# Attention software pipeline re-laid on one per-batch slot timeline, with some pieces split and some waits moved

A Trainium2 kernel in raw Bass, reviewed for correctness before it was run.

## The reference

~~~python
import numpy as np
import jax
import jax.numpy as jnp
def _softmax(x, axis=-1):
    return jax.nn.softmax(x, axis=axis)
def _gelu(x):
    return jax.nn.gelu(x, approximate=True)
def _silu(x):
    return jax.nn.silu(x)
def _sigmoid(x):
    return jax.nn.sigmoid(x)
def _layernorm(x, axis=-1, eps=1e-05):
    m = jnp.mean(x, axis=axis, keepdims=True)
    v = jnp.var(x, axis=axis, keepdims=True)
    return (x - m) / jnp.sqrt(v + eps)
def _scatter_add(tgt, idx, src, axis=0):
    return tgt.at[idx].add(src)
def _segment_sum(src, seg, n):
    return jax.ops.segment_sum(src, seg, n)
kernel_name = 'mk_hybrid_d1_jaxref_r8_c53c1b'
def setup_inputs(seed: int=0):
    np.random.seed(seed)
    _w = jnp.asarray
    def _L0_attn_a_setup():
        import jax, jax.numpy as jnp
        import numpy as np
        EMBED = 128
        HEADS = 16
        HEAD_DIM = EMBED // HEADS
        key = jax.random.key(seed)
        k1, k2, k3, k4, k5 = jax.random.split(key, 5)
        B, S = (2, 256)
        scale = 1.0 / np.sqrt(EMBED)
        return {'input_tensor': jax.random.normal(k1, (B, S, EMBED), dtype=jnp.float32), 'qkv_weight': jax.random.normal(k2, (3 * EMBED, EMBED), dtype=jnp.float32) * scale, 'qkv_bias': jax.random.normal(k3, (3 * EMBED,), dtype=jnp.float32) * 0.02, 'out_weight': jax.random.normal(k4, (EMBED, EMBED), dtype=jnp.float32) * scale, 'out_bias': jax.random.normal(k5, (EMBED,), dtype=jnp.float32) * 0.02}
    _L0_attn_a_in = _L0_attn_a_setup()
    def _L0_attn_b_setup():
        import jax, jax.numpy as jnp
        import numpy as np
        D = 128
        H = 16
        DH = D // H
        B, N = (4, 128)
        key = jax.random.key(seed)
        k0, k1, k2 = jax.random.split(key, 3)
        x = jax.random.normal(k0, (B, N, D), jnp.float32)
        Wkqv = jax.random.normal(k1, (H, D, 2 * D + DH), jnp.float32) * 0.02
        bkqv = jnp.zeros((H, 2 * D + DH), jnp.float32)
        Wp = jax.random.normal(k2, (D, D), jnp.float32) * 0.02
        bp = jnp.zeros((D,), jnp.float32)
        return {'x': x, 'Wkqv': Wkqv, 'bkqv': bkqv, 'Wp': Wp, 'bp': bp}
    _L0_attn_b_in = _L0_attn_b_setup()
    def _L0_ffn_setup():
        import jax, jax.numpy as jnp
        import numpy as np
        TOP_K = 2
        NUM_EXPERTS = 8
        B, T, H, F = (4, 256, 128, 512)
        key = jax.random.key(seed)
        ks = jax.random.split(key, 6)
        s_in = 1.0 / np.sqrt(H)
        s_ff = 1.0 / np.sqrt(F)
        return {'x': jax.random.normal(ks[0], (B, T, H), dtype=jnp.float32), 'router_w': jax.random.normal(ks[1], (NUM_EXPERTS, H), dtype=jnp.float32) * s_in, 'router_b': jax.random.normal(ks[2], (NUM_EXPERTS,), dtype=jnp.float32) * 0.01, 'gate_w': jax.random.normal(ks[3], (NUM_EXPERTS, F, H), dtype=jnp.float32) * s_in, 'up_w': jax.random.normal(ks[4], (NUM_EXPERTS, F, H), dtype=jnp.float32) * s_in, 'down_w': jax.random.normal(ks[5], (NUM_EXPERTS, H, F), dtype=jnp.float32) * s_ff}
    _L0_ffn_in = _L0_ffn_setup()
    _d = {'L0_attn_a_input_tensor': _L0_attn_a_in['input_tensor'], 'L0_attn_a_qkv_weight': _L0_attn_a_in['qkv_weight'], 'L0_attn_a_qkv_bias': _L0_attn_a_in['qkv_bias'], 'L0_attn_a_out_weight': _L0_attn_a_in['out_weight'], 'L0_attn_a_out_bias': _L0_attn_a_in['out_bias'], 'L0_attn_b_Wkqv': _L0_attn_b_in['Wkqv'], 'L0_attn_b_bkqv': _L0_attn_b_in['bkqv'], 'L0_attn_b_Wp': _L0_attn_b_in['Wp'], 'L0_attn_b_bp': _L0_attn_b_in['bp'], 'L0_ffn_router_w': _L0_ffn_in['router_w'], 'L0_ffn_router_b': _L0_ffn_in['router_b'], 'L0_ffn_gate_w': _L0_ffn_in['gate_w'], 'L0_ffn_up_w': _L0_ffn_in['up_w'], 'L0_ffn_down_w': _L0_ffn_in['down_w']}
    _x0 = _d['L0_attn_a_input_tensor']
    _d['L0_attn_a_input_tensor'] = jax.random.normal(jax.random.fold_in(jax.random.key(seed), 1), (8, 256, 128), dtype=_x0.dtype)
    del _x0
    return _d
def reference(L0_attn_a_input_tensor, L0_attn_a_qkv_weight, L0_attn_a_qkv_bias, L0_attn_a_out_weight, L0_attn_a_out_bias, L0_attn_b_Wkqv, L0_attn_b_bkqv, L0_attn_b_Wp, L0_attn_b_bp, L0_ffn_router_w, L0_ffn_router_b, L0_ffn_gate_w, L0_ffn_up_w, L0_ffn_down_w):
    def _L0_attn_a_ref(input_tensor, qkv_weight, qkv_bias, out_weight, out_bias):
        import jax, jax.numpy as jnp
        import numpy as np
        EMBED = 128
        HEADS = 16
        HEAD_DIM = EMBED // HEADS
        B, S, D = input_tensor.shape
        qkv = jnp.einsum('bsd,ed->bse', input_tensor, qkv_weight) + qkv_bias
        q, k, v = jnp.split(qkv, 3, axis=-1)
        def to_heads(t):
            return t.reshape(B, S, HEADS, HEAD_DIM).transpose(0, 2, 1, 3)
        q, k, v = (to_heads(q), to_heads(k), to_heads(v))
        scores = jnp.einsum('bhqd,bhkd->bhqk', q, k) / jnp.sqrt(jnp.float32(HEAD_DIM))
        probs = jax.nn.softmax(scores, axis=-1)
        attn = jnp.einsum('bhqk,bhkd->bhqd', probs, v)
        attn = attn.transpose(0, 2, 1, 3).reshape(B, S, D)
        out = jnp.einsum('bsd,ed->bse', attn, out_weight) + out_bias
        return out
    def _L0_attn_b_ref(x, Wkqv, bkqv, Wp, bp):
        import jax, jax.numpy as jnp
        import numpy as np
        D = 128
        H = 16
        DH = D // H
        B, N = (4, 128)
        Bm, Nm, Dm = x.shape
        y = jnp.einsum('bnd,hde->bhne', x, Wkqv) + bkqv[None, :, None, :]
        k = y[..., :Dm]
        q = y[..., Dm:2 * Dm]
        v = y[..., 2 * Dm:]
        A = jnp.einsum('bhnd,bhmd->bhnm', q, k) / jnp.sqrt(jnp.float32(Dm))
        mask = jnp.tril(jnp.ones((Nm, Nm), dtype=bool))
        A = jnp.where(mask[None, None], A, -jnp.inf)
        A = jax.nn.softmax(A, axis=-1)
        sa = jnp.einsum('bhnm,bhmd->bnhd', A, v).reshape(Bm, Nm, Dm)
        return sa @ Wp + bp
    def _L0_ffn_ref(x, router_w, router_b, gate_w, up_w, down_w):
        import jax, jax.numpy as jnp
        import numpy as np
        TOP_K = 2
        NUM_EXPERTS = 8
        B, T, H, F = (4, 256, 128, 512)
        logits = jnp.einsum('bth,eh->bte', x, router_w) + router_b
        topv, topi = jax.lax.top_k(logits, TOP_K)
        gates = jax.nn.softmax(topv, axis=-1)
        def body(acc, inputs):
            e, gw, uw, dw = inputs
            w = jnp.sum(gates * (topi == e), axis=-1)
            h = jax.nn.silu(jnp.einsum('bth,fh->btf', x, gw)) * jnp.einsum('bth,fh->btf', x, uw)
            y = jnp.einsum('btf,hf->bth', h, dw)
            return (acc + y * w[..., None], None)
        init = jnp.zeros_like(x)
        xs = (jnp.arange(NUM_EXPERTS), gate_w, up_w, down_w)
        out, _ = jax.lax.scan(body, init, xs)
        return out
    x = L0_attn_a_input_tensor
    x = x + _L0_attn_a_ref(_layernorm(x, axis=-1), L0_attn_a_qkv_weight, L0_attn_a_qkv_bias, L0_attn_a_out_weight, L0_attn_a_out_bias)
    x = x + _L0_ffn_ref(_layernorm(x, axis=-1), L0_ffn_router_w, L0_ffn_router_b, L0_ffn_gate_w, L0_ffn_up_w, L0_ffn_down_w)
    x = x + _L0_attn_b_ref(_layernorm(x, axis=-1), L0_attn_b_Wkqv, L0_attn_b_bkqv, L0_attn_b_Wp, L0_attn_b_bp)
    x = x + _L0_ffn_ref(_layernorm(x, axis=-1), L0_ffn_router_w, L0_ffn_router_b, L0_ffn_gate_w, L0_ffn_up_w, L0_ffn_down_w)
    return x
_drawn_inputs = setup_inputs
def setup_inputs(seed=0):
    import zlib
    import numpy as np
    out = dict(_drawn_inputs(seed))
    spreads = {'L0_attn_b_bkqv': (0.0, 0.1), 'L0_attn_b_bp': (0.0, 0.1)}
    factors = {}
    for name, (base, spread) in spreads.items():
        noise = np.random.default_rng([zlib.crc32(name.encode()), seed]).standard_normal(out[name].shape)
        drawn = base * np.exp(spread * noise) if base else spread * noise
        out[name] = jnp.asarray(drawn.astype(out[name].dtype))
    for name, factor in factors.items():
        out[name] = (out[name] * factor).astype(out[name].dtype)
    return out
~~~

## The kernel before

This version passed the check below.

Parts that the change does not touch are left out, as marked.

~~~python
from contextlib import ExitStack
import concourse.bass as bass
from concourse import mybir
ALU = mybir.AluOpType
ACT = mybir.ActivationFunctionType
AX_X = mybir.AxisListType.X
F32 = mybir.dt.float32
F32R = mybir.dt.float32r
BF16 = mybir.dt.bfloat16
I32 = mybir.dt.int32
U32 = mybir.dt.uint32
P = 128
BATCH, SEQ, D = 8, 256, 128
TOKENS = BATCH * SEQ
TILES = TOKENS // P
CH = SEQ // P
HEADS, DH = 16, 8
GROUPS = 4
QUAD = 32
VCOLS = 16
EXPERTS, TOPK, FF = 8, 2, 512
FCH = FF // P
SLOT_TILES = TILES * TOPK + EXPERTS
RING = 4
LN_EPS = 1e-5
MASKED = -1.0e30
# ... lines 27 to 32 left out
CONST, CONST_COLS = columns(dict(ident=P, ones=P, head=HEADS, group=GROUPS))
MOE_CONST, MOE_COLS = columns(dict(rank=EXPERTS, full=TILES, upto=EXPERTS * EXPERTS, tile_no=SLOT_TILES, row_no=P,
                                   part_no=1, digit=SLOT_TILES, pair_no=TOPK * TILES, pad_row=SLOT_TILES))
def behind(eng, sem, value):
    if isinstance(value, int) and value <= 0:
        return
    eng.wait_ge(sem, value)
def layer_norm_stats(nc, sem, x_res, mean_var, stats, rstd, work):
    moments, std_in, std_out = sem("moments"), sem("std_in"), sem("std_out")
    with nc.Block() as block:
        @block.vector
        def _(dve):
# ... lines 45 to 51 left out
            dve.wait_ge(moments, 2 * TILES)
            dve.tensor_scalar(rstd, mean_var[:, :, 1], LN_EPS, None, ALU.add).then_inc(std_in, 1)
            dve.wait_ge(std_out, 1)
            dve.reciprocal(rstd, rstd)
# ... lines 56 to 68 left out
def attention(nc, kept, causal, x_res, mean_var, rstd, stats, cst, ident, ident_bf, causal_bf, weights, split_w=None):
    scale = float((D if causal else DH) ** -0.5)
    UNITS = HEADS // 2 if causal else 4
    with ExitStack() as ctx:
        tag = "c" if causal else "a"
        def sb(name, shape, dt):
            return ctx.enter_context(nc.sbuf_tensor(f"{tag}_{name}", shape, dt))
        def sem(name):
            return kept.enter_context(nc.semaphore(f"{tag}_{name}"))
        WCOLS = HEADS * P if causal else 2 * GROUPS * 3 * QUAD
        w_hi = sb("w_hi", [P, WCOLS], F32R)
        w_lo = sb("w_lo", [P, WCOLS], F32R)
        V_COLS = P + HEADS if causal else P
# ... lines 82 to 91 left out
        if causal:
            with (nc.sbuf_tensor("c_wqT", [P, HEADS, P], F32) as wqT, nc.sbuf_tensor("c_wkT", [P, HEADS, P], F32) as wkT,
                  nc.sbuf_tensor("c_bq", [P, HEADS], F32) as bq, nc.sbuf_tensor("c_bk", [P, HEADS], F32) as bk,
                  nc.sbuf_tensor("c_bqk", [P, HEADS], F32) as bqk,
                  nc.psum_tensor("c_ps_m", [P, HEADS * P], F32) as ps_m, nc.psum_tensor("c_ps_c", [P, 512], F32) as ps_c):
# ... lines 97 to 128 left out
        else:
            with nc.sbuf_tensor("a_wqk", [P, WCOLS], F32) as wqk:
                def load_all(sp):
                    load(sp)
                    sp.dma_start(wqk[:, :], weights["wqk"]).then_inc(loaded, 16)
                    sp.dma_start(bias[:, 0:2 * GROUPS], weights["bqk"]).then_inc(loaded, 16)
                    gate_w, up_w, big, (gate_in, up_in, down_in), down_w = split_w
                    for w, w_in in ((gate_w, gate_in), (up_w, up_in)):
# ... lines 137 to 148 left out
        TWO = range(2)
        xn = sb("xn", [P, CH, P], F32)
        x_hi = [sb(f"x_hi{p}", [P, SEQ], F32R) for p in TWO]
        x_lo = [sb(f"x_lo{p}", [P, SEQ], F32R) for p in TWO]
        v_st = [sb(f"v_st{p}", [P, CH, HEADS, VCOLS], F32) for p in TWO]
        row_max = [sb(f"row_max{p}", [P, HEADS, CH], F32) for p in TWO]
        shift = [sb(f"shift{p}", [P, HEADS, CH], F32) for p in TWO]
        o_all = [sb(f"o_all{p}", [P, GROUPS, SEQ], F32) for p in TWO]
        r_inv = sb("r_inv", [P, HEADS], F32)
        att = sb("att", [P, HEADS, DH], F32)
        att_t = sb("att_t", [P, P], F32)
        ST_COLS = SEQ + P if causal else 2 * SEQ
        probs = sb("probs", [P, 8, ST_COLS], F32)
        if causal:
            t_hi = [sb(f"t_hi{p}", [P, HEADS, SEQ], F32R) for p in TWO]
            t_lo = [sb(f"t_lo{p}", [P, HEADS, SEQ], F32R) for p in TWO]
            neg_max = sb("neg_max", [HEADS, SEQ], F32R)
            u_row = [sb(f"u_row{p}", [P, CH, HEADS], F32) for p in TWO]
            pick = sb("pick", [HEADS, HEADS], F32R)
            m_row = sb("m_row", [P, HEADS, CH], F32)
        else:
            q_st = [sb(f"q_st{p}", [P, GROUPS, SEQ], F32R) for p in TWO]
            k_all = sb("k_all", [P, GROUPS, SEQ], F32)
            k_st = [sb(f"k_st{p}", [P, HEADS, SEQ], F32R) for p in TWO]
        def bank(name, n=1):
            return ctx.enter_context(nc.psum_tensor(f"{tag}_{name}", [P, 512 * n], F32))
# ... lines 175 to 179 left out
        consts_set = sem("consts_set")
        xn_ready, xt_done, xhi_ready, xlo_ready = sem("xn_ready"), sem("xt_done"), sem("xhi_ready"), sem("xlo_ready")
        v_done, v_ready, bias_added = sem("v_done"), sem("v_ready"), sem("bias_added")
        proj_done, proj_hi, proj_lo = sem("proj_done"), sem("proj_hi"), sem("proj_lo")
        s_done, max_done, shift_ready, shift_t_done, shift_set = (
            sem("s_done"), sem("max_done"), sem("shift_ready"), sem("shift_t_done"), sem("shift_set"))
        st_done, exp_done, o_done, o_kept = sem("st_done"), sem("exp_done"), sem("o_done"), sem("o_kept")
        ot_done, rinv_done, att_done, att_t_done, att_t_kept, out_done, res_done = (
            sem("ot_done"), sem("rinv_done"), sem("att_done"), sem("att_t_done"), sem("att_t_kept"),
            sem("out_done"), sem("res_done"))
        if causal:
            m_done, cut_begun, cut_done = sem("m_done"), sem("cut_begun"), sem("cut_done")
        else:
            k_spread, split_hi, split_lo = sem("k_spread"), sem("split_hi"), sem("split_lo")
        probs_ready = cut_done if causal else exp_done
        N_CONST = 6 if causal else 9
        SLOTS = 22
        UNIT_SLOT, SPREAD_SLOT, ST_SLOT, S_SLOT, AV_SLOT = 2, 3, 3, 6, 8
        END_SLOTS = {7: (0, 0), 9: (0, 1), 11: (0, 2), 13: (1, 0), 15: (1, 1), 17: (1, 2)}
        SPLIT_SLOTS = {10: 0, 16: 1}
        def pipeline(pieces, Fori):
            def step(i, parity, head, middle, tail):
                for s in range(SLOTS):
                    if head and s == 0:
                        pieces["norm"](i, parity)
                    if middle and s == 1:
                        pieces["shift"](i - 1, 1 - parity)
                    if head and s == 1:
                        pieces["v"](i, parity)
                    if head and 0 <= s - UNIT_SLOT < UNITS:
                        pieces["project"](i, parity, s - UNIT_SLOT)
                    if middle and 0 <= s - ST_SLOT < HEADS:
                        pieces["shifted"](i - 1, 1 - parity, s - ST_SLOT)
                    if head and not causal and 0 <= s - SPREAD_SLOT < HEADS // 2:
                        for h in range(2 * (s - SPREAD_SLOT), 2 * (s - SPREAD_SLOT) + 2):
                            pieces["spread_k"](i, parity, h)
                    if head and 0 <= s - S_SLOT < HEADS:
                        pieces["scores"](i, parity, s - S_SLOT)
                    if middle and s >= AV_SLOT and (s - AV_SLOT) % 4 == 0 and (s - AV_SLOT) // 4 < GROUPS:
                        pieces["values"](i - 1, 1 - parity, (s - AV_SLOT) // 4)
                    if tail and s in END_SLOTS:
                        pieces["end"](i - 2, parity, *END_SLOTS[s], i if head else None)
                    if head and not causal and s in SPLIT_SLOTS:
                        pieces["split"](i, SPLIT_SLOTS[s])
            step(0, 0, True, False, False)
            step(1, 1, True, True, False)
            with Fori(0, BATCH // 2 - 1) as pair:
                step(2 * pair + 2, 0, True, True, True)
                step(2 * pair + 3, 1, True, True, True)
            step(BATCH, 0, False, True, True)
            step(BATCH + 1, 1, False, False, True)
        def nothing(*_):
            pass
        with nc.Block() as block:
            @block.gpsimd
            def _(pool):
                for p in TWO:
                    pool.memset(v_st[p][:, :, :, DH:DH + 1], 1.0).then_inc(consts_set, 1)
                    pool.memset(v_st[p][:, :, :, DH + 1:VCOLS], 0.0).then_inc(consts_set, 1)
                def norm(b, p):
                    pool.wait_ge(xn_ready, b + 1)
                    for c in range(CH):
                        pool.tensor_tensor(x_res[:, b * CH + c, :], x_res[:, b * CH + c, :], bo[:, :],
                                           ALU.add).then_inc(bias_added, 1)
                def spread_k(b, p, h):
                    behind(pool, st_done, HEADS * (b - 1))
                    pool.wait_ge(proj_lo, b * UNITS + h // 8 + 1)
                    mask = cst("group")[0:3 * QUAD, h % 4:h % 4 + 1].to_broadcast([3 * QUAD, SEQ])
                    pool.tensor_tensor(k_st[p][0:3 * QUAD, h, :], k_all[0:3 * QUAD, h // 4, :], mask, ALU.mult
                                       ).then_inc(k_spread, 1)
                def split(i, n):
                    pool.wait_ge(split_hi, 2 * i + n + 1)
                    hi, lo = split_w[n]
                    pool.tensor_tensor(lo[:, i, :], lo[:, i, :].bitcast(F32), hi[:, i, :].bitcast(F32),
                                       ALU.subtract).then_inc(split_lo, 1)
                def shifted(b, p, h):
                    if causal:
                        pool.wait_ge(exp_done, HEADS * b + h + 1)
                        pool.sem_inc(cut_begun, 1)
                        slot, at = (h - h % 2) % 8, (0, SEQ)[h % 2]
                        diag = probs[:, slot:slot + 2, at:at + P]
                        pool.affine_select(out=diag, in_=diag, compare_op=ALU.is_ge, fill=0.0, base=0,
                                           pattern=[[0, 2], [1, P]], channel_multiplier=-1).then_inc(cut_done, 1)
                pipeline(dict(norm=norm, v=nothing, project=nothing, spread_k=spread_k, scores=nothing, split=split,
                              shifted=shifted, values=nothing, end=nothing, shift=nothing), pool.Fori)
            @block.scalar
            def _(act):
                def norm(b, p):
                    act.wait_ge(xt_done, b + 1)
                    behind(act, st_done, HEADS * (b - 1))
                    act.copy(x_hi[p][:, :], ps_p[1][:, 0:SEQ]).then_inc(xhi_ready, 1)
                def project(b, p, u):
                    act.wait_ge(proj_done, b * UNITS + u + 1)
                    if not causal and u < 2:
                        behind(act, k_spread, HEADS * b)
                    for r in range(2):
                        src = ps_p[u % 2][:, r * SEQ:(r + 1) * SEQ]
                        if causal:
                            h = 2 * u + r
                            dst, n, col = t_hi[p][:, h, :], P, h
                        elif u < 2:
                            dst, n, col = k_all[0:3 * QUAD, 2 * u + r, :].bitcast(F32R), 3 * QUAD, GROUPS + 2 * u + r
                        else:
                            dst, n, col = q_st[p][0:3 * QUAD, 2 * (u - 2) + r, :], 3 * QUAD, 2 * (u - 2) + r
                        last = act.activation(dst, src[0:n, :], ACT.Identity, bias=bias[0:n, col:col + 1])
                    last.then_inc(proj_hi, 1)
                def shifted(b, p, h):
                    n = HEADS * b + h
                    act.wait_ge(st_done, n + 1)
                    behind(act, o_done, GROUPS * b + h // 4 - 1)
                    if causal:
                        slot, width = (h - h % 2) % 8, (SEQ, P)[h % 2]
                        at = (0, SEQ)[h % 2]
                        act.activation(probs[:, slot:slot + 2, at:at + width],
                                       ps_st[h % 2][:, 0:2 * width].rearrange("p (n q) -> p n q", q=width),
                                       ACT.Exp, scale=scale).then_inc(exp_done, 1)
                    else:
                        act.activation(probs[:, h % 8, :], ps_st[h % 2][:, 0:ST_COLS], ACT.Exp, scale=scale
                                       ).then_inc(exp_done, 1)
                def shift_(b, p):
                    if not causal:
                        act.wait_ge(shift_set, 2 * b + 1)
                        for g in range(2, GROUPS):
                            last = act.copy(q_st[p][3 * QUAD:3 * QUAD + HEADS, g, :], ps_o[0:HEADS, 0:SEQ])
                        last.then_inc(shift_set, 1)
                def split(i, n):
                    hi, lo = split_w[n]
                    act.wait_ge(split_w[2], 3 * 16)
                    act.copy(hi[:, i, :], lo[:, i, :].bitcast(F32)).then_inc(split_hi, 1)
                def values(b, p, g):
                    act.wait_ge(o_done, GROUPS * b + g + 1)
                    act.copy(o_all[p][:, g, :], ps_o[:, 0:SEQ]).then_inc(o_kept, 1)
                def end(b, p, c, part, _):
                    if part == 1:
                        act.wait_ge(att_t_done, CH * b + c + 1)
                        act.copy(att_t[:, :], ps_x[:, 0:P]).then_inc(att_t_kept, 1)
                pipeline(dict(norm=norm, v=nothing, project=project, spread_k=nothing, scores=nothing, split=split,
                              shifted=shifted, values=values, end=end, shift=shift_), act.Fori)
            @block.vector
            def _(dve):
                dve.memset(ps_o[:, :], 0.0).then_inc(consts_set, 1)
                if causal:
                    dve.tensor_copy(pick[:, :], ident[0:HEADS, 0:HEADS]).then_inc(consts_set, 1)
                else:
                    for p in TWO:
                        dve.memset(q_st[p][3 * QUAD:P, :, :].bitcast(F32), 0.0).then_inc(consts_set, 1)
                        dve.tensor_copy(k_st[p][3 * QUAD:P, :, :],
                                        cst("head")[3 * QUAD:P, :].unsqueeze(2).to_broadcast([QUAD, HEADS, SEQ])
                                        ).then_inc(consts_set, 1)
                def norm(b, p):
                    behind(dve, xt_done, b)
                    for c in range(CH):
                        t = b * CH + c
                        mean = mean_var[:, t:t + 1, 0] if isinstance(t, int) else mean_var[:, bass.ds(t, 1), 0]
                        scl = rstd[:, t:t + 1] if isinstance(t, int) else rstd[:, bass.ds(t, 1)]
                        last = dve.tensor_scalar(xn[:, c, :], x_res[:, t, :], mean, scl, ALU.subtract, ALU.mult)
                    last.then_inc(xn_ready, 1)
                    dve.wait_ge(xhi_ready, b + 1)
                    dve.tensor_tensor(x_lo[p][:, :], ps_p[1][:, 0:SEQ], x_hi[p][:, :].bitcast(F32),
                                      ALU.subtract).then_inc(xlo_ready, 1)
                def v(b, p):
                    dve.wait_ge(v_done, b + 1)
                    for c in range(CH):
                        last = dve.tensor_tensor(v_st[p][:, c, :, 0:DH],
                                                 ps_x[:, c * V_COLS:c * V_COLS + P].rearrange("p (h d) -> p h d", d=DH),
                                                 bv[:, :].rearrange("p (h d) -> p h d", d=DH), ALU.add)
                    if causal:
                        for c in range(CH):
                            at = c * V_COLS + P
                            last = dve.tensor_tensor(u_row[p][:, c, :], ps_x[:, at:at + HEADS], u_bias[:, :], ALU.add)
                    last.then_inc(v_ready, 1)
                def project(b, p, u):
                    dve.wait_ge(proj_hi, b * UNITS + u + 1)
                    for r in range(2):
                        src = ps_p[u % 2][:, r * SEQ:(r + 1) * SEQ]
# ... lines 355 to 357 left out
                        elif u < 2:
                            a, z, col = 2 * QUAD, 3 * QUAD, GROUPS + 2 * u + r
                            hi = k_all[a:z, 2 * u + r, :].bitcast(F32R)
                            lo = hi
                        else:
                            a, z, col = QUAD, 2 * QUAD, 2 * (u - 2) + r
                            hi = q_st[p][a:z, 2 * (u - 2) + r, :]
# ... lines 365 to 367 left out
                    last.then_inc(proj_lo, 1)
                def scores(b, p, h):
                    dve.wait_ge(s_done, HEADS * b + h + 1)
                    if causal:
                        dve.tensor_reduce(row_max[p][:, h, 0:1], ps_s[h % 2][:, 0:P], AX_X, ALU.max)
                        dve.tensor_reduce(row_max[p][:, h, 1:2], ps_s[h % 2][:, P:P + SEQ], AX_X,
                                          ALU.max).then_inc(max_done, 1)
                    else:
                        dve.tensor_reduce(row_max[p][:, h, :], ps_s[h % 2][:, :].rearrange("p (c k) -> p c k", k=SEQ),
                                          AX_X, ALU.max).then_inc(max_done, 1)
                def shift_(b, p):
                    dve.wait_ge(max_done, HEADS * (b + 1))
                    if causal:
                        u = u_row[p][:, :, :].rearrange("p c h -> p h c")
                        dve.tensor_tensor(m_row[:, :, :], row_max[p][:, :, :], u, ALU.add).then_inc(m_done, 1)
                        dve.wait_ge(m_done, b + 1)
                        dve.tensor_tensor(shift[p][:, :, :], u, m_row[:, :, :], ALU.subtract).then_inc(shift_ready, 1)
                    else:
                        dve.tensor_scalar(shift[p][:, :, :], row_max[p][:, :, :], -1.0, None,
                                          ALU.mult).then_inc(shift_ready, 1)
                    dve.wait_ge(shift_t_done, b + 1)
                    if causal:
                        behind(dve, st_done, HEADS * b)
                        dve.tensor_copy(neg_max[:, :], ps_o[0:HEADS, 0:SEQ]).then_inc(shift_set, 1)
                    else:
                        for g in range(2):
                            last = dve.tensor_copy(q_st[p][3 * QUAD:3 * QUAD + HEADS, g, :], ps_o[0:HEADS, 0:SEQ])
                        last.then_inc(shift_set, 1)
                def end(b, p, c, part, _):
                    n = CH * b + c
                    if part == 0:
                        dve.wait_ge(ot_done, n + 1)
                        o = ps_x[:, :].rearrange("p (h r) -> p h r", r=QUAD)
                        dve.reciprocal(r_inv[:, :], o[:, :, DH]).then_inc(rinv_done, 1)
                        dve.wait_ge(rinv_done, n + 1)
                        dve.tensor_tensor(att[:, :, :], o[:, :, 0:DH],
                                          r_inv[:, :].unsqueeze(2).to_broadcast([P, HEADS, DH]), ALU.mult
                                          ).then_inc(att_done, 1)
                    if part == 2:
                        dve.wait_ge(out_done, n + 1)
                        dve.wait_ge(bias_added, n + 1)
                        dve.tensor_tensor(x_res[:, n, :], ps_x[:, 0:P], x_res[:, n, :], ALU.add).then_inc(res_done, 1)
                pipeline(dict(norm=norm, v=v, project=project, spread_k=nothing, scores=scores, split=nothing,
                              shifted=nothing, values=nothing, end=end, shift=shift_), dve.Fori)
            @block.tensor
            def _(pe):
                pe.wait_ge(consts_set, N_CONST)
                def three(out, hi_l, lo_l, hi_r, lo_r, first=True, last=True):
                    pe.matmul(out, hi_l, hi_r, start=first, stop=False)
                    pe.matmul(out, hi_l, lo_r, start=False, stop=False)
                    return pe.matmul(out, lo_l, hi_r, start=False, stop=last)
                def norm(b, p):
                    pe.wait_ge(xn_ready, b + 1)
                    behind(pe, proj_lo, UNITS * b)
                    for c in range(CH):
                        last = pe.transpose(ps_p[1][:, c * P:(c + 1) * P], xn[:, c, :], ident)
                    last.then_inc(xt_done, 1)
                def v(b, p):
                    pe.wait_ge(xlo_ready, b + 1)
                    for c in range(CH):
                        cols = slice(c * P, (c + 1) * P)
                        last = three(ps_x[:, c * V_COLS:(c + 1) * V_COLS], x_hi[p][:, cols], x_lo[p][:, cols],
                                     wv_hi[:, :], wv_lo[:, :])
                    last.then_inc(v_done, 1)
                def project(b, p, u):
                    behind(pe, proj_lo, b * UNITS + u - 1)
                    for r in range(2):
                        if causal:
                            cols, n = slice((2 * u + r) * P, (2 * u + r + 1) * P), P
                        else:
                            g = (GROUPS + 2 * u + r) if u < 2 else 2 * (u - 2) + r
                            cols, n = slice(g * 3 * QUAD, (g + 1) * 3 * QUAD), 3 * QUAD
                        last = three(ps_p[u % 2][0:n, r * SEQ:(r + 1) * SEQ], w_hi[:, cols], w_lo[:, cols],
                                     x_hi[p][:, :], x_lo[p][:, :])
                    last.then_inc(proj_done, 1)
                def scores(b, p, h):
                    behind(pe, max_done, HEADS * b + h - 1)
                    out = ps_s[h % 2]
                    if causal:
                        pe.wait_ge(proj_lo, b * UNITS + h // 2 + 1)
                        pe.matmul(out[:, 0:P], t_hi[p][:, h, 0:P], x_hi[p][:, 0:P], start=True, stop=False)
                        pe.matmul(out[:, 0:P], ident_bf, causal_bf, start=False, stop=True)
                        pe.matmul(out[:, P:P + SEQ], t_hi[p][:, h, P:SEQ], x_hi[p][:, :], start=True, stop=False)
                        last = pe.matmul(out[:, SEQ:SEQ + P], ident_bf, causal_bf, start=False, stop=True)
                    else:
                        pe.wait_ge(proj_lo, b * UNITS + 2 + h // 8 + 1)
                        pe.wait_ge(k_spread, HEADS * b + h + 1)
                        for c in range(CH):
                            last = pe.matmul(out[:, c * SEQ:(c + 1) * SEQ],
                                             q_st[p][0:3 * QUAD, h // 4, c * P:(c + 1) * P], k_st[p][0:3 * QUAD, h, :],
                                             start=True, stop=True)
                    last.then_inc(s_done, 1)
                def shift_(b, p):
                    pe.wait_ge(shift_ready, b + 1)
                    behind(pe, o_kept, GROUPS * b)
                    for c in range(CH):
                        last = pe.transpose(ps_o[0:HEADS, c * P:(c + 1) * P], shift[p][:, :, c], ident)
                    last.then_inc(shift_t_done, 1)
                def shifted(b, p, h):
                    n = HEADS * b + h
                    if h == 0:
                        pe.wait_ge(shift_set, b + 1 if causal else 2 * b + 2)
                    behind(pe, exp_done, n - 1)
                    out = ps_st[h % 2]
                    if causal:
# ... lines 473 to 478 left out
                        for n in range(2):
                            one = pair + n
                            last = pe.matmul(both[:, n, :], pick[:, one:one + 1].to_broadcast([HEADS, P]),
                                             neg_max[:, q], start=False, stop=(n == 1))
                    else:
                        for c in range(CH):
                            last = pe.matmul(out[:, c * SEQ:(c + 1) * SEQ], k_st[p][:, h, c * P:(c + 1) * P],
                                             q_st[p][:, h // 4, :], start=True, stop=True)
                    last.then_inc(st_done, 1)
                def values(b, p, g):
                    n = GROUPS * b + g
                    pe.wait_ge(probs_ready, 4 * (n + 1))
                    pe.wait_ge(v_ready, b + 1)
                    behind(pe, o_kept, n)
                    for c in range(CH):
                        for k in range(4):
                            pr = probs[:, 4 * (g % 2) + k, :]
                            rows = slice(k * QUAD, k * QUAD + VCOLS)
                            if causal and c == 1:
                                out, pr = ps_o[rows, P:SEQ], pr[:, SEQ:SEQ + P]
                            else:
                                out, pr = ps_o[rows, 0:SEQ], pr[:, c * SEQ:(c + 1) * SEQ]
                            last = pe.matmul(out, v_st[p][:, c, 4 * g + k, :], pr, start=(c == 0), stop=(c == CH - 1))
                    last.then_inc(o_done, 1)
                def end(b, p, c, part, i):
                    n = CH * b + c
                    if part == 0:
                        pe.wait_ge(o_kept, GROUPS * (b + 1))
                        if c == 1:
                            pe.wait_ge(res_done, n)
                        elif i is not None:
                            pe.wait_ge(v_ready, i + 1)
                        else:
                            behind(pe, res_done, n)
                        for g in range(GROUPS):
                            last = pe.transpose(ps_x[:, g * P:(g + 1) * P], o_all[p][:, g, c * P:(c + 1) * P], ident)
                        last.then_inc(ot_done, 1)
                    elif part == 1:
                        pe.wait_ge(att_done, n + 1)
                        pe.transpose(ps_x[:, 0:P], att[:, :, :].rearrange("p h d -> p (h d)"), ident).then_inc(att_t_done, 1)
                    else:
                        pe.wait_ge(att_t_kept, n + 1)
                        pe.matmul(ps_x[:, 0:P], att_t[:, :], wo[:, :], start=True, stop=True).then_inc(out_done, 1)
                pipeline(dict(norm=norm, v=v, project=project, spread_k=nothing, scores=scores, split=nothing,
                              shifted=shifted, values=values, end=end, shift=shift_), pe.Fori)
def experts(nc, kept, layer, x_res, mean_var, rstd, stats, cst, ident, ones_bf, below_bf, gate_w, up_w, down_w, router_w,
            router_b, moe_consts, xn_dram, y_dram, rings):
    with ExitStack() as ctx:
        def sb(name, shape, dt):
            return ctx.enter_context(nc.sbuf_tensor(f"m{layer}_{name}", shape, dt))
        def sem(name):
            return kept.enter_context(nc.semaphore(f"m{layer}_{name}"))
        tables = sb("tables", [P, MOE_COLS], F32)
        tables_in = sem("tables_in")
# ... lines 533 to 544 left out
        BEFORE = 16 * layer * (SLOT_TILES // RING)
        shape = [P, TILES, EXPERTS]
        def gather(pool, t):
            pool.indirect_dma_start(out=xs[t % RING][:, :], out_offset=None, in_=xn_dram[:, :],
                                    in_offset=bass.IndirectOffsetOnAxis(ap=src_row[:, t:t + 1], axis=0)
                                    ).then_inc(in_landed[t % RING], 16)
        with ExitStack() as rctx:
            def rb(name, shape, dt):
                return rctx.enter_context(nc.sbuf_tensor(f"m{layer}_{name}", shape, dt))
            PAIRS = TOPK * TILES
# ... lines 555 to 590 left out
            ps_t = [rctx.enter_context(nc.psum_tensor(f"m{layer}_ps_t{i}", [P, 512], F32)) for i in range(4)]
            ps_l = rctx.enter_context(nc.psum_tensor(f"m{layer}_ps_l", [P, 512], F32))
            ps_n = rctx.enter_context(nc.psum_tensor(f"m{layer}_ps_n", [P, 512], F32))
            ps_c = rctx.enter_context(nc.psum_tensor(f"m{layer}_ps_c", [P, 512], F32))
            ps_w = rctx.enter_context(nc.psum_tensor(f"m{layer}_ps_w", [P, 512], F32))
# ... lines 596 to 600 left out
            TPB = 4
            with nc.Block() as block:
# ... lines 603 to 609 left out
                def _(dve):
# ... lines 611 to 646 left out
                    then(dve.tensor_tensor(first_slot[:, :], end_tile[:, :], n_tiles[:, :], ALU.subtract))
                    then(dve.tensor_scalar(first_slot[:, :], first_slot[:, :], float(P), None, ALU.mult))
                    dve.wait_ge(counted, 2)
                    then(dve.tensor_tensor(place[:, :, :], ps_n[:, 0:TILES * EXPERTS].rearrange("p (t e) -> p t e", e=EXPERTS),
# ... lines 651 to 654 left out
                    then(dve.tensor_copy(slot_i[:, :], slot_f[:, :]))
                    then(dve.tensor_scalar(tile_i[:, :], slot_i[:, :], P.bit_length() - 1, None, ALU.arith_shift_right))
                    then(dve.tensor_scalar(in_tile_i[:, :], slot_i[:, :], P - 1, None, ALU.bitwise_and))
                    then(dve.tensor_copy(tile_of[:, :], tile_i[:, :]))
# ... lines 659 to 734 left out
                @block.gpsimd
                def _(pool):
                    pool.wait_ge(tiles_known, 1)
                    pool.tensor_tensor(named[:, :, 1, :], tile_is[:, :, :],
                                       table("pair_no").unsqueeze(2).to_broadcast([P, PAIRS, SLOT_TILES]), ALU.mult
                                       ).then_inc(named_hi, 1)
                    pool.wait_ge(xn_written, 16 * (TILES // TPB))
                    pool.wait_ge(rows_ready, 1)
                    for t in range(RING):
                        gather(pool, t)
        with ExitStack() as ectx:
            def eb(name, shape, dt):
                return ectx.enter_context(nc.sbuf_tensor(f"m{layer}_{name}", shape, dt))
            TWO = range(2)
            HALF = FF // 2
# ... lines 750 to 756 left out
            ps = [ectx.enter_context(nc.psum_tensor(f"m{layer}_ps{i}", [P, 512], F32)) for i in range(8)]
# ... lines 758 to 762 left out
            QUADS = SLOT_TILES // RING
            def quads(step, Fori):
                for j in range(RING):
                    step(0, j)
# ... lines 767 to 771 left out
            with nc.Block() as block:
# ... lines 773 to 839 left out
                def _(dve):
                    def low(t, p):
                        dve.wait_ge(hi_ready, t + 1)
                        dve.tensor_tensor(xs_lo[p][:, :], ps_x[:, 0:P], xs_hi[p][:, :].bitcast(F32),
# ... lines 844 to 878 left out
                @block.gpsimd
                def _(pool):
                    for t in range(SLOT_TILES + 2):
                        if t + RING < SLOT_TILES:
                            pool.wait_ge(t_done, t + 1)
                            gather(pool, t + RING)
                        if t >= 2:
                            pool.wait_ge(y_kept, t - 1)
                            pool.indirect_dma_start(
                                out=y_dram[:, :], out_offset=bass.IndirectOffsetOnAxis(ap=dst_row[:, t - 2:t - 1], axis=0),
                                in_=ys[(t - 2) % RING][:, :], in_offset=None).then_inc(out_landed[(t - 2) % RING], 16)
                @block.sync
                def _(sp):
# ... lines 892 to 898 left out
def hybrid_kernel(nc, ins, out):
    with ExitStack() as ctx:
        def sb(name, shape, dt):
            return ctx.enter_context(nc.sbuf_tensor(name, shape, dt))
        def sem(name):
            return ctx.enter_context(nc.semaphore(name))
# ... lines 905 to 915 left out
        xn_dram = nc.dram_tensor("xn_dram", (TOKENS, D), F32, kind="Internal").ap()
        y_dram = nc.dram_tensor("y_dram", (TOPK * TOKENS + SLOT_TILES * P, D), F32, kind="Internal").ap()
# ... lines 918 to 921 left out
        with nc.sbuf_tensor("to_cast", [P, 2, P], F32) as to_cast:
# ... lines 923 to 952 left out
def constants():
# ... lines 954 to 968 left out
    put(m, MOE_CONST, "digit", np.tile(EXPERTS ** (1 + np.arange(RING)), SLOT_TILES // RING))
# ... lines 970 to 975 left out
def kernel(**inputs):
# ... lines 977 to 1008 left out
    ins = {k: nc.dram_tensor(f"in_{k}", v.shape, mybir.dt.from_np(v.dtype), kind="ExternalInput").ap()
           for k, v in arrays.items()}
    out = nc.dram_tensor("out_x", (TILES * P, D), F32, kind="ExternalOutput").ap()
# ... lines 1012 to 1015 left out
~~~

## The change

The attention pipeline used to finish all scores of a batch in one step and all shifted products in the next. Each batch now follows one timeline of slots cut into steps of 19 (plain) or 20 (causal), so late scores, shifted products and value products spill into the following step and overlap the next batch's head. Normalisation is split into `center`, `norm` and `low`, and the shift into `shift` and `keep_shift`, so that no engine idles on a cross-engine round trip. Waits that guard buffer reuse are made finer or moved to match the new order.

~~~diff
--- before.py
+++ after.py
@@ -192,36 +192,56 @@
         else:
             k_spread, split_hi, split_lo = sem("k_spread"), sem("split_hi"), sem("split_lo")
         probs_ready = cut_done if causal else exp_done
         N_CONST = 6 if causal else 9
-        SLOTS = 22
-        UNIT_SLOT, SPREAD_SLOT, ST_SLOT, S_SLOT, AV_SLOT = 2, 3, 3, 6, 8
-        END_SLOTS = {7: (0, 0), 9: (0, 1), 11: (0, 2), 13: (1, 0), 15: (1, 1), 17: (1, 2)}
-        SPLIT_SLOTS = {10: 0, 16: 1}
+        CENTER, NORM, LOW = 0, 2, 3
+        if causal:
+            STEP, UNIT_AT, V_AT, S_AT = 20, list(range(4, 4 + UNITS)), 4, 7
+        else:
+            STEP, UNIT_AT, V_AT, S_AT = 19, [3, 4, 5, 7], 6, 8
+        SPREAD_AT, SHIFT = 4, S_AT + HEADS + 1
+        ST_AT = SHIFT + 2
+        AV_AT = ST_AT + 4
+        END_AT = 45
+        SPLIT_AT = (12, 17)
         def pipeline(pieces, Fori):
+            def slot(b, p, at, newest):
+                if at == CENTER:
+                    pieces["center"](b, p)
+                if at == NORM:
+                    pieces["norm"](b, p)
+                if at == LOW:
+                    pieces["low"](b, p)
+                if at in UNIT_AT:
+                    pieces["project"](b, p, UNIT_AT.index(at))
+                if at == V_AT:
+                    pieces["v"](b, p)
+                if not causal and 0 <= at - SPREAD_AT < HEADS // 2:
+                    for h in range(2 * (at - SPREAD_AT), 2 * (at - SPREAD_AT) + 2):
+                        pieces["spread_k"](b, p, h)
+                if not causal and at in SPLIT_AT:
+                    pieces["split"](b, SPLIT_AT.index(at))
+                if at == SHIFT:
+                    pieces["shift"](b, p)
+                if at == SHIFT + 1:
+                    pieces["keep_shift"](b, p)
+                if 0 <= at - ST_AT < HEADS:
+                    pieces["shifted"](b, p, at - ST_AT)
+                if 0 <= at - S_AT < HEADS:
+                    pieces["scores"](b, p, at - S_AT)
+                if 0 <= at - AV_AT < 4 * GROUPS and (at - AV_AT) % 4 == 0:
+                    pieces["values"](b, p, (at - AV_AT) // 4)
+                if 0 <= at - END_AT < 6 * CH and (at - END_AT) % 2 == 0:
+                    pieces["end"](b, p, (at - END_AT) // 6, (at - END_AT) % 6 // 2, newest)
             def step(i, parity, head, middle, tail):
-                for s in range(SLOTS):
-                    if head and s == 0:
-                        pieces["norm"](i, parity)
-                    if middle and s == 1:
-                        pieces["shift"](i - 1, 1 - parity)
-                    if head and s == 1:
-                        pieces["v"](i, parity)
-                    if head and 0 <= s - UNIT_SLOT < UNITS:
-                        pieces["project"](i, parity, s - UNIT_SLOT)
-                    if middle and 0 <= s - ST_SLOT < HEADS:
-                        pieces["shifted"](i - 1, 1 - parity, s - ST_SLOT)
-                    if head and not causal and 0 <= s - SPREAD_SLOT < HEADS // 2:
-                        for h in range(2 * (s - SPREAD_SLOT), 2 * (s - SPREAD_SLOT) + 2):
-                            pieces["spread_k"](i, parity, h)
-                    if head and 0 <= s - S_SLOT < HEADS:
-                        pieces["scores"](i, parity, s - S_SLOT)
-                    if middle and s >= AV_SLOT and (s - AV_SLOT) % 4 == 0 and (s - AV_SLOT) // 4 < GROUPS:
-                        pieces["values"](i - 1, 1 - parity, (s - AV_SLOT) // 4)
-                    if tail and s in END_SLOTS:
-                        pieces["end"](i - 2, parity, *END_SLOTS[s], i if head else None)
-                    if head and not causal and s in SPLIT_SLOTS:
-                        pieces["split"](i, SPLIT_SLOTS[s])
+                newest = i if head else None
+                for s in range(STEP):
+                    if tail:
+                        slot(i - 2, parity, 2 * STEP + s, newest)
+                    if middle:
+                        slot(i - 1, 1 - parity, STEP + s, newest)
+                    if head:
+                        slot(i, parity, s, newest)
             step(0, 0, True, False, False)
             step(1, 1, True, True, False)
             with Fori(0, BATCH // 2 - 1) as pair:
                 step(2 * pair + 2, 0, True, True, True)
@@ -235,15 +255,16 @@
             def _(pool):
                 for p in TWO:
                     pool.memset(v_st[p][:, :, :, DH:DH + 1], 1.0).then_inc(consts_set, 1)
                     pool.memset(v_st[p][:, :, :, DH + 1:VCOLS], 0.0).then_inc(consts_set, 1)
-                def norm(b, p):
+                def center(b, p):
                     pool.wait_ge(xn_ready, b + 1)
                     for c in range(CH):
                         pool.tensor_tensor(x_res[:, b * CH + c, :], x_res[:, b * CH + c, :], bo[:, :],
                                            ALU.add).then_inc(bias_added, 1)
                 def spread_k(b, p, h):
-                    behind(pool, st_done, HEADS * (b - 1))
+                    if not isinstance(b, int) or b >= 2:
+                        pool.wait_ge(st_done, HEADS * (b - 2) + h + 1)
                     pool.wait_ge(proj_lo, b * UNITS + h // 8 + 1)
                     mask = cst("group")[0:3 * QUAD, h % 4:h % 4 + 1].to_broadcast([3 * QUAD, SEQ])
                     pool.tensor_tensor(k_st[p][0:3 * QUAD, h, :], k_all[0:3 * QUAD, h // 4, :], mask, ALU.mult
                                        ).then_inc(k_spread, 1)
@@ -259,15 +280,17 @@
                         slot, at = (h - h % 2) % 8, (0, SEQ)[h % 2]
                         diag = probs[:, slot:slot + 2, at:at + P]
                         pool.affine_select(out=diag, in_=diag, compare_op=ALU.is_ge, fill=0.0, base=0,
                                            pattern=[[0, 2], [1, P]], channel_multiplier=-1).then_inc(cut_done, 1)
-                pipeline(dict(norm=norm, v=nothing, project=nothing, spread_k=spread_k, scores=nothing, split=split,
-                              shifted=shifted, values=nothing, end=nothing, shift=nothing), pool.Fori)
+                pipeline(dict(center=center, norm=nothing, low=nothing, v=nothing, project=nothing, spread_k=spread_k,
+                              scores=nothing, split=split, shifted=shifted, values=nothing, end=nothing,
+                              shift=nothing, keep_shift=nothing), pool.Fori)
             @block.scalar
             def _(act):
                 def norm(b, p):
                     act.wait_ge(xt_done, b + 1)
-                    behind(act, st_done, HEADS * (b - 1))
+                    if causal:
+                        behind(act, st_done, HEADS * (b - 1))
                     act.copy(x_hi[p][:, :], ps_p[1][:, 0:SEQ]).then_inc(xhi_ready, 1)
                 def project(b, p, u):
                     act.wait_ge(proj_done, b * UNITS + u + 1)
                     if not causal and u < 2:
@@ -295,9 +318,9 @@
                                        ACT.Exp, scale=scale).then_inc(exp_done, 1)
                     else:
                         act.activation(probs[:, h % 8, :], ps_st[h % 2][:, 0:ST_COLS], ACT.Exp, scale=scale
                                        ).then_inc(exp_done, 1)
-                def shift_(b, p):
+                def keep_shift(b, p):
                     if not causal:
                         act.wait_ge(shift_set, 2 * b + 1)
                         for g in range(2, GROUPS):
                             last = act.copy(q_st[p][3 * QUAD:3 * QUAD + HEADS, g, :], ps_o[0:HEADS, 0:SEQ])
@@ -312,10 +335,11 @@
                 def end(b, p, c, part, _):
                     if part == 1:
                         act.wait_ge(att_t_done, CH * b + c + 1)
                         act.copy(att_t[:, :], ps_x[:, 0:P]).then_inc(att_t_kept, 1)
-                pipeline(dict(norm=norm, v=nothing, project=project, spread_k=nothing, scores=nothing, split=split,
-                              shifted=shifted, values=values, end=end, shift=shift_), act.Fori)
+                pipeline(dict(center=nothing, norm=norm, low=nothing, v=nothing, project=project, spread_k=nothing,
+                              scores=nothing, split=split, shifted=shifted, values=values, end=end,
+                              shift=nothing, keep_shift=keep_shift), act.Fori)
             @block.vector
             def _(dve):
                 dve.memset(ps_o[:, :], 0.0).then_inc(consts_set, 1)
                 if causal:
@@ -325,16 +349,17 @@
                         dve.memset(q_st[p][3 * QUAD:P, :, :].bitcast(F32), 0.0).then_inc(consts_set, 1)
                         dve.tensor_copy(k_st[p][3 * QUAD:P, :, :],
                                         cst("head")[3 * QUAD:P, :].unsqueeze(2).to_broadcast([QUAD, HEADS, SEQ])
                                         ).then_inc(consts_set, 1)
-                def norm(b, p):
+                def center(b, p):
                     behind(dve, xt_done, b)
                     for c in range(CH):
                         t = b * CH + c
                         mean = mean_var[:, t:t + 1, 0] if isinstance(t, int) else mean_var[:, bass.ds(t, 1), 0]
                         scl = rstd[:, t:t + 1] if isinstance(t, int) else rstd[:, bass.ds(t, 1)]
                         last = dve.tensor_scalar(xn[:, c, :], x_res[:, t, :], mean, scl, ALU.subtract, ALU.mult)
                     last.then_inc(xn_ready, 1)
+                def low(b, p):
                     dve.wait_ge(xhi_ready, b + 1)
                     dve.tensor_tensor(x_lo[p][:, :], ps_p[1][:, 0:SEQ], x_hi[p][:, :].bitcast(F32),
                                       ALU.subtract).then_inc(xlo_ready, 1)
                 def v(b, p):
@@ -384,8 +409,9 @@
                         dve.tensor_tensor(shift[p][:, :, :], u, m_row[:, :, :], ALU.subtract).then_inc(shift_ready, 1)
                     else:
                         dve.tensor_scalar(shift[p][:, :, :], row_max[p][:, :, :], -1.0, None,
                                           ALU.mult).then_inc(shift_ready, 1)
+                def keep_shift(b, p):
                     dve.wait_ge(shift_t_done, b + 1)
                     if causal:
                         behind(dve, st_done, HEADS * b)
                         dve.tensor_copy(neg_max[:, :], ps_o[0:HEADS, 0:SEQ]).then_inc(shift_set, 1)
@@ -406,10 +432,11 @@
                     if part == 2:
                         dve.wait_ge(out_done, n + 1)
                         dve.wait_ge(bias_added, n + 1)
                         dve.tensor_tensor(x_res[:, n, :], ps_x[:, 0:P], x_res[:, n, :], ALU.add).then_inc(res_done, 1)
-                pipeline(dict(norm=norm, v=v, project=project, spread_k=nothing, scores=scores, split=nothing,
-                              shifted=nothing, values=nothing, end=end, shift=shift_), dve.Fori)
+                pipeline(dict(center=center, norm=nothing, low=low, v=v, project=project, spread_k=nothing,
+                              scores=scores, split=nothing, shifted=nothing, values=nothing, end=end,
+                              shift=shift_, keep_shift=keep_shift), dve.Fori)
             @block.tensor
             def _(pe):
                 pe.wait_ge(consts_set, N_CONST)
                 def three(out, hi_l, lo_l, hi_r, lo_r, first=True, last=True):
@@ -430,8 +457,10 @@
                                      wv_hi[:, :], wv_lo[:, :])
                     last.then_inc(v_done, 1)
                 def project(b, p, u):
                     behind(pe, proj_lo, b * UNITS + u - 1)
+                    if u == 0:
+                        pe.wait_ge(xlo_ready, b + 1)
                     for r in range(2):
                         if causal:
                             cols, n = slice((2 * u + r) * P, (2 * u + r + 1) * P), P
                         else:
@@ -518,10 +547,11 @@
                         pe.transpose(ps_x[:, 0:P], att[:, :, :].rearrange("p h d -> p (h d)"), ident).then_inc(att_t_done, 1)
                     else:
                         pe.wait_ge(att_t_kept, n + 1)
                         pe.matmul(ps_x[:, 0:P], att_t[:, :], wo[:, :], start=True, stop=True).then_inc(out_done, 1)
-                pipeline(dict(norm=norm, v=v, project=project, spread_k=nothing, scores=scores, split=nothing,
-                              shifted=shifted, values=values, end=end, shift=shift_), pe.Fori)
+                pipeline(dict(center=nothing, norm=norm, low=nothing, v=v, project=project, spread_k=nothing,
+                              scores=scores, split=nothing, shifted=shifted, values=values, end=end,
+                              shift=shift_, keep_shift=nothing), pe.Fori)
 def experts(nc, kept, layer, x_res, mean_var, rstd, stats, cst, ident, ones_bf, below_bf, gate_w, up_w, down_w, router_w,
             router_b, moe_consts, xn_dram, y_dram, rings):
     with ExitStack() as ctx:
         def sb(name, shape, dt):
~~~

## The check

The check is the build for the chip, then a run in the instruction-level simulator with its race detector on. The run must end, and the outputs must be finite and agree with the reference within bounds. The ways it can end:

A. it passes
B. a data race: two accesses to the same memory (SBUF, PSUM or DRAM) that nothing orders, a PSUM bank conflict among them
C. a semaphore race: a wait that different increments can meet, or an increment or clear that is not ordered with a wait and can change what the wait sees
D. deadlock or hang: instructions wait on each other for ever, whether the build finds the cycle, the simulator stops, or the run times out
E. NaN or inf turns up in an output or on the way
F. wrong values: finite, but they differ from the reference by more than the check allows
G. a read of memory that was never written or still holds another tile's data, or an access out of bounds
H. the build refuses the kernel: no space, an operand or instruction that the hardware rules do not allow, or a check of the builder such as low-precision accumulation
I. the chip stops the program with an error

## The review, before the run

**Deadlock.** Every engine walks the same piece order: tail, middle, head within a slot, then the order inside `slot`. It is enough that each wait names an increment from an earlier piece, or from an earlier engine of the same piece. Positions below are in a batch's own frame, plain / causal.
- Scores end at 23 / 22 and shift is at 25 / 24, so `max_done >= HEADS*(b+1)` is met.
- PE shift waits `o_kept >= GROUPS*b`. `values(b-1,3)` falls at 43-19=24 / 42-20=22, which is earlier.
- `keep_shift` (causal) waits `st_done >= HEADS*b`. `shifted(b-1,15)` is at 41-20=21, before 25.
- ACT `norm` (causal) waits for `shifted(b-2,15)`, at slot 1 of the step; norm is slot 2.
- `spread_k(b,0)` is at slot 4. `shifted(b-2,15)` is also slot 4, tail first, and `shifted(b-2,0)` is long past.
- Exp for head 8 needs `values(b,0)`: 31 before 35, 30 before 34.
- `end` part 0 needs `v(b+2)`, at 44 in both modes, before 45. It also needs `values(b,3)`, at 43 / 42.
- `project` u=0 and `low` share slot 3 in the plain form, and `slot` emits `low` first.

**Coverage.** Scores, shifted, values and end each occur 16, 16, 4 and 6 times per batch. The last `end` is at 55, inside 57 / 60. Splits at 12 and 17 stay in the head. Steps 8 and 9 drain batches 6 and 7 with the right parity.

**q_st (least trust).** The plain ACT `norm` no longer waits on `st_done`, while `shifted(b-2,11..15)` now runs in step b. ACT first overwrites `q_st[p]` in `project` u=2, at slot 5. ACT's own `shifted(b-2,15)` comes at slot 4 and executes `act.wait_ge(st_done, n + 1)`, which is `HEADS*(b-1)`. Program order therefore replaces the removed wait. DVE's low rows follow `proj_hi`. The shift rows follow `shift_t_done`, which PE raises after those reads.

**k_st.** The new `pool.wait_ge(st_done, HEADS * (b - 2) + h + 1)` covers exactly the last reader of head h. Other heads occupy other columns. Batches 0 and 1 skip it. Inside `Fori` b is at least 2, so the value is positive.

**k_all.** `behind(act, k_spread, HEADS * b)` still guards it.

**x_hi, x_lo.** In the plain form, only `v` and `project` read them on PE. ACT waits `xt_done`, which PE raises after those matmuls in order. The causal form keeps its `st_done` wait because `x_hi` is also the key operand; `t_hi` and `t_lo` follow from it.

**First projection.** `project` now precedes `v`, and the added `pe.wait_ge(xlo_ready, b + 1)` covers both the operands and reuse of `ps_p[1]` after the transpose.

**v_st.** DVE writes after `v_done`. PE issues `v(b)` after `values(b-2,3)` (slot 5 before 6, slot 2 before 4).

**PSUM banks.** The order of use is unchanged in each.
- `ps_o`: shift, four values, next shift; no value product falls between shift and keep_shift.
- `ps_x`: `v(i)`, then both ends of i-2. `xlo_ready` carries DVE's earlier residual add, and `v_ready` guards the first end.
- `ps_s` and `ps_st` alternate in head order behind `max_done` and `exp_done`.

Accumulation flags are untouched.

**Other buffers.** `probs` reuse is guarded by `o_done`. `neg_max` is guarded by `st_done`. `o_all[p]` is rewritten only after PE has passed the older end. `u_row` and `row_max` are read after a wait on the later `max_done`. `xn` is guarded by `xt_done`.

**Semaphores.** `shift_set` has two producers, DVE then ACT. DVE's next increment follows `shift_t_done`, and PE raises that after waiting `2*b + 2`. The other changed waits each have one producer.

**Build and numerics.** All four dictionaries carry every key that `slot` uses. There are no new tensors, banks or semaphores, and the arithmetic is unchanged. Some lines of the causal `shifted` and DVE `project` are not shown; they are unchanged.

A 89%, B 5%, C 1%, D 2%, E 0.5%, F 1%, G 0.5%, H 1%, I 0%.
Forecast: A

## The result

The version passed the check.

## An earlier try

An earlier version of this change deadlocked:

~~~text
DeadlockException: Deadlock detected!
simulate(): machine quiescent with 20 timeline(s) still parked — deadlock:
  core 0 I-1180: parked on SemWait { wait: SyncWait { sync_type: semaphore, id: 125, ant_name: Some("a_xhi_ready"), wait_mode: sem_ge_reg, wait_value: None, wait_reg: Some("DVE_tmp_1177") }, receive_overhead_ns: 7 }
  core 0 I-1880: parked on DeviceAcquire { device: Engine { engine: PE, component: WAIT_STAGE }, role: OTHER, parts: DeviceParts { mask: 65535, mode: 0 } }
  core 0 I-1880: parked on SemWait { wait: SyncWait { sync_type: semaphore, id: 126, ant_name: Some("a_xlo_ready"), wait_mode: sem_ge_reg, wait_value: None, wait_reg: Some("PE_tmp_1854") }, receive_overhead_ns: 29 }
  core 0 I-1881: parked on DeviceAcquire { device: Engine { engine: PE, component: WAIT_STAGE }, role: OTHER, parts: DeviceParts { mask: 65535, mode: 0 } }
  core 0 I-1882: parked on DeviceAcquire { device: Engine { engine: PE, component: WAIT_STAGE }, role: OTHER, parts: DeviceParts { mask: 65535, mode: 0 } }
  core 0 I-1883: parked on DeviceAcquire { device: Engine { engine: PE, component: WAIT_STAGE }, role: OTHER, parts: DeviceParts { mask: 65535, mode: 0 } }
[cut]
~~~

From that version to this one:

~~~diff
--- before.py
+++ after.py
@@ -282,19 +282,20 @@
                         pool.affine_select(out=diag, in_=diag, compare_op=ALU.is_ge, fill=0.0, base=0,
                                            pattern=[[0, 2], [1, P]], channel_multiplier=-1).then_inc(cut_done, 1)
                 pipeline(dict(center=center, norm=nothing, low=nothing, v=nothing, project=nothing, spread_k=spread_k,
                               scores=nothing, split=split, shifted=shifted, values=nothing, end=nothing,
                               shift=nothing, keep_shift=nothing), pool.Fori)
             @block.scalar
             def _(act):
                 def norm(b, p):
                     act.wait_ge(xt_done, b + 1)
-                    behind(act, st_done, HEADS * (b - 1))
+                    if causal:
+                        behind(act, st_done, HEADS * (b - 1))
                     act.copy(x_hi[p][:, :], ps_p[1][:, 0:SEQ]).then_inc(xhi_ready, 1)
                 def project(b, p, u):
                     act.wait_ge(proj_done, b * UNITS + u + 1)
                     if not causal and u < 2:
                         behind(act, k_spread, HEADS * b)
                     for r in range(2):
                         src = ps_p[u % 2][:, r * SEQ:(r + 1) * SEQ]
                         if causal:
                             h = 2 * u + r
~~~

## Why

The run shows that this version ends with correct outputs and no reported race. The earlier try differs only in `if causal:` around one ACT wait in `norm`, so that wait decides why the first form hung.

**The removed ACT wait.** In the plain form `S_AT` is 8, so `SHIFT` is 25 and `ST_AT` is 27, and `shifted(b,15)` sits at 42. With `STEP` 19 that is slot 4 of the step whose head is batch b+2.

For head batch b the pieces stand in this order:
- Slot 2: ACT `norm(b)`, which in the earlier try held `behind(act, st_done, HEADS * (b - 1))`.
- Slot 3: PE `shifted(b-2,14)`, then DVE `low(b)`, then PE `project(b,0)` with `pe.wait_ge(xlo_ready, b + 1)`.
- Slot 4: PE `shifted(b-2,15)`, which raises `st_done` to `HEADS*(b-1)`.

ACT waits at slot 2 for a count that PE raises only at slot 4. PE stops at slot 3 on `xlo_ready`. DVE's `low` owes that and waits on `xhi_ready`, which ACT's `norm` owes.

By hand, the first batch whose wait `behind` does not skip is 2, in the first loop trip. There `st_done` would stand at 15 against 16. The message agrees on two legs: DVE is parked on `a_xhi_ready` and PE on `a_xlo_ready`, both with register values, as inside `Fori`. The ACT leg is not in the printed text, and neither is the trip.

The causal form keeps the wait safely. `ST_AT` is 26, so `shifted(b-2,15)` is at 41 - 40 = slot 1, before `norm`.

**What still guards the plain buffers.**
- PE reads `x_hi[p]` in the plain form in `v` and `project`, both after a wait for DVE's `low`, which reads it too. PE runs both for batch b-2 before the transposes that raise `xt_done`, and ACT waits for that.
- ACT first rewrites `q_st[p]` in `project` u=2, at slot 5. Its own `shifted(b-2,15)` at slot 4 has executed `act.wait_ge(st_done, n + 1)`, with `n + 1 = HEADS*(b-1)`. The wait on `proj_done` gives the same order, because PE runs these project units after `shifted(b-2,15)`. Unit u=2 rewrites groups 0 and 1, last read by `shifted(b-2,7)`; u=3, at slot 7, rewrites groups 2 and 3, which `shifted(b-2,8..15)` reads. Moving u=3 ahead of slot 4 would break the cover (not run).

**`k_st[p]`.** Column h was last read by `shifted(b-2,h)`, and Pool waits `HEADS * (b - 2) + h + 1`, exactly that increment. Without the `+ 1`, this wait alone would stop one reader short. Pool's next wait, on `proj_lo`, would still order that reader in this schedule, because PE issues `project(b,0)` after `shifted(b-2,7)` and `project(b,1)` after `shifted(b-2,15)` (not run).

**First projection.** `project` now precedes `v`, which used to be PE's first wait on `xlo_ready`. The added wait orders u=0 after both operand halves are written. It also keeps u=1 from overwriting `ps_p[1]` while `low` reads it. In the plain form, leaving it out would unorder the matmul against those writes (not run).

**Shared PSUM.** `ps_x` passes from `v(i)` (44 in the older batch's frame) to the ends (45 to 55), with `pe.wait_ge(v_ready, i + 1)`. `ps_o` passes from `values(b-1,3)` (24 plain, 22 causal) to `shift(b)` (25, 24), with `behind(pe, o_kept, GROUPS * b)`.

**Not settled.** No variant without the finer `k_st` wait or the added `xlo_ready` wait is shown. No timing is shown, so whether the new schedule is faster is open. Part of causal `shifted` is left out, so the exact reads that its kept wait protects cannot be quoted.

## On a chip

No run on a chip is shown, so the engines' real relative speeds and any gain from the new overlap are open. The ordering argued here rests on the code's semaphores, on each engine executing its waits in program order, and on PE completing matmuls in program order, which the Trainium skill's page "TensorE: Matmul & The Clock Gate" states. None of these depends on the simulator's timing.

## The review in hindsight

The forecast was right. The deciding step was the `q_st` paragraph. It placed `shifted(b-2,11..15)` in step b, put the first ACT write at slot 5, and found a replacement cover in ACT's own `act.wait_ge(st_done, n + 1)` at slot 4. That is exactly the wait the earlier try duplicated too early.

The deadlock section also used the right method: one common slot frame for all engines, with each listed wait checked against the place of its increment. Checking causal `norm` against slot 1 shows why the wait may stay there.

One step was left short. The review treats the plain wait only as something removed that needs a replacement. It does not say that keeping it would have hung: slot 2 on ACT waiting for slot 4 on PE, with the new `xlo_ready` wait at slot 3 between them. Its own numbers contain that result, and stating it would have shown that the removal is required rather than merely allowed.

The remark that causal keeps the wait "because `x_hi` is also the key operand" can be confirmed in the printed lines for `scores` only. The `shifted` matmuls that it also covers are among the lines left out.

## What to carry to other kernels

When pieces of a software pipeline move between slots, put every wait and the increment it needs into one slot frame across all engines. A wait whose increment now comes later closes a cycle if the incrementing engine stops, in between, on something the waiter owes. Check waits that did not change as well as new ones: the earlier try hung on an old wait whose increment had moved from the previous step to two slots after it. Before dropping such a wait, look, for each buffer it guarded, for a wait that still stands before the buffer's next overwrite and covers its last read.
